# Start-up credits on the store-completion semaphores that gate reuse of the token, U and Toeplitz staging buffers

A Trainium2 kernel in raw Bass, reviewed for correctness before it was run.

## The reference

~~~python
import numpy as np
import jax
import jax.numpy as jnp
def _softmax(x, axis=-1):
    return jax.nn.softmax(x, axis=axis)
def _gelu(x):
    return jax.nn.gelu(x, approximate=True)
def _silu(x):
    return jax.nn.silu(x)
def _sigmoid(x):
    return jax.nn.sigmoid(x)
def _layernorm(x, axis=-1, eps=1e-05):
    m = jnp.mean(x, axis=axis, keepdims=True)
    v = jnp.var(x, axis=axis, keepdims=True)
    return (x - m) / jnp.sqrt(v + eps)
def _scatter_add(tgt, idx, src, axis=0):
    return tgt.at[idx].add(src)
def _segment_sum(src, seg, n):
    return jax.ops.segment_sum(src, seg, n)
kernel_name = 'mk_audio_tower_d1_tok_audfeat512_r4_4b8731'
def setup_inputs(seed: int=0):
    np.random.seed(seed)
    _w = jnp.asarray
    def _rec_inputs():
        import jax
        import jax.numpy as jnp
        _rk = jax.random.key(seed)
        x = -0.000125008 + 0.999885 * jax.random.normal(jax.random.fold_in(_rk, 1), (32, 375, 128), jnp.float32)
        return x
    x = _rec_inputs()
    def _L0_tok_setup():
        import jax, jax.numpy as jnp
        import numpy as np
        from jax import lax
        B, L, F, K = (32, 512, 128, 128)
        LOUT = L - K + 1
        key = jax.random.key(seed)
        k1, k2 = jax.random.split(key)
        x = jax.random.normal(k1, (B, L, F), dtype=jnp.float32)
        W = jax.random.normal(k2, (F, F), dtype=jnp.float32) / np.float32(np.sqrt(F))
        b = jnp.zeros((F,), dtype=jnp.float32)
        return {'x': x, 'W': W, 'b': b}
    _L0_tok_all = _L0_tok_setup()
    _L0_tok_in = {k: v for k, v in _L0_tok_all.items() if k in ('W', 'b')}
    del _L0_tok_all
    def _L0_attn_setup():
        import jax, jax.numpy as jnp
        import numpy as np
        NUM_HEADS = 8
        EMBED_DIM = 128
        EXPAND = 3
        RPE_DIM = 128
        RPE_LAYERS = 3
        B, N = (4, 512)
        D1 = EXPAND * EMBED_DIM // NUM_HEADS * NUM_HEADS
        HEAD_DIM = D1 // NUM_HEADS
        def srms(x):
            d = x.shape[-1]
            rms = jnp.linalg.norm(x, axis=-1, keepdims=True) * d ** (-0.5)
            return x / (rms + 1e-08)
        def rpe_net(idx, Wp, bp, Wl, bl, Wr, br):
            h = idx @ Wp.T + bp
            for i in range(Wl.shape[0]):
                h = jax.nn.relu(srms(h)) @ Wl[i].T + bl[i]
            return jax.nn.relu(srms(h)) @ Wr.T + br
        key = jax.random.key(seed)
        ks = jax.random.split(key, 12)
        s = 0.02
        return {'x': jax.random.normal(ks[0], (B, N, EMBED_DIM), jnp.float32), 'Wu': jax.random.normal(ks[1], (D1, EMBED_DIM), jnp.float32) * s, 'bu': jnp.zeros((D1,), jnp.float32), 'Wv': jax.random.normal(ks[2], (D1, EMBED_DIM), jnp.float32) * s, 'bv': jnp.zeros((D1,), jnp.float32), 'Wo': jax.random.normal(ks[3], (EMBED_DIM, D1), jnp.float32) * s, 'bo': jnp.zeros((EMBED_DIM,), jnp.float32), 'Wp': jax.random.normal(ks[4], (RPE_DIM, 1), jnp.float32) * s, 'bp': jax.random.normal(ks[5], (RPE_DIM,), jnp.float32) * s, 'Wl': jax.random.normal(ks[6], (RPE_LAYERS, RPE_DIM, RPE_DIM), jnp.float32) * s, 'bl': jax.random.normal(ks[7], (RPE_LAYERS, RPE_DIM), jnp.float32) * s, 'Wr': jax.random.normal(ks[8], (NUM_HEADS * HEAD_DIM, RPE_DIM), jnp.float32) * s, 'br': jax.random.normal(ks[9], (NUM_HEADS * HEAD_DIM,), jnp.float32) * s}
    _L0_attn_all = _L0_attn_setup()
    _L0_attn_in = {k: v for k, v in _L0_attn_all.items() if k in ('Wu', 'bu', 'Wv', 'bv', 'Wo', 'bo', 'Wp', 'bp', 'Wl', 'bl', 'Wr', 'br')}
    del _L0_attn_all
    def _L0_ffn_setup():
        import jax, jax.numpy as jnp
        import numpy as np
        D_MODEL = 128
        D_FF = 512
        NUM_EXPERTS = 8
        TOP_K = 2
        key = jax.random.key(seed)
        ks = jax.random.split(key, 8)
        B, S = (2, 1024)
        scale_in = 1.0 / np.sqrt(D_MODEL)
        scale_ff = 1.0 / np.sqrt(D_FF)
        x = jax.random.normal(ks[0], (B, S, D_MODEL), dtype=jnp.float32)
        Wg = jax.random.uniform(ks[1], (D_MODEL, NUM_EXPERTS), jnp.float32, -scale_in, scale_in)
        bg = jax.random.uniform(ks[2], (NUM_EXPERTS,), jnp.float32, -scale_in, scale_in)
        W1 = jax.random.uniform(ks[3], (NUM_EXPERTS, D_MODEL, D_FF), jnp.float32, -scale_in, scale_in)
        b1 = jax.random.uniform(ks[4], (NUM_EXPERTS, D_FF), jnp.float32, -scale_in, scale_in)
        W2 = jax.random.uniform(ks[5], (NUM_EXPERTS, D_FF, D_MODEL), jnp.float32, -scale_ff, scale_ff)
        b2 = jax.random.uniform(ks[6], (NUM_EXPERTS, D_MODEL), jnp.float32, -scale_ff, scale_ff)
        return {'x': x, 'Wg': Wg, 'bg': bg, 'W1': W1, 'b1': b1, 'W2': W2, 'b2': b2}
    _L0_ffn_all = _L0_ffn_setup()
    _L0_ffn_in = {k: v for k, v in _L0_ffn_all.items() if k in ('Wg', 'bg', 'W1', 'b1', 'W2', 'b2')}
    del _L0_ffn_all
    return {'x': x, 'L0_tok_W': _L0_tok_in['W'], 'L0_tok_b': _L0_tok_in['b'], 'L0_attn_Wu': _L0_attn_in['Wu'], 'L0_attn_bu': _L0_attn_in['bu'], 'L0_attn_Wv': _L0_attn_in['Wv'], 'L0_attn_bv': _L0_attn_in['bv'], 'L0_attn_Wo': _L0_attn_in['Wo'], 'L0_attn_bo': _L0_attn_in['bo'], 'L0_attn_Wp': _L0_attn_in['Wp'], 'L0_attn_bp': _L0_attn_in['bp'], 'L0_attn_Wl': _L0_attn_in['Wl'], 'L0_attn_bl': _L0_attn_in['bl'], 'L0_attn_Wr': _L0_attn_in['Wr'], 'L0_attn_br': _L0_attn_in['br'], 'L0_ffn_Wg': _L0_ffn_in['Wg'], 'L0_ffn_bg': _L0_ffn_in['bg'], 'L0_ffn_W1': _L0_ffn_in['W1'], 'L0_ffn_b1': _L0_ffn_in['b1'], 'L0_ffn_W2': _L0_ffn_in['W2'], 'L0_ffn_b2': _L0_ffn_in['b2']}
def reference(x, L0_tok_W, L0_tok_b, L0_attn_Wu, L0_attn_bu, L0_attn_Wv, L0_attn_bv, L0_attn_Wo, L0_attn_bo, L0_attn_Wp, L0_attn_bp, L0_attn_Wl, L0_attn_bl, L0_attn_Wr, L0_attn_br, L0_ffn_Wg, L0_ffn_bg, L0_ffn_W1, L0_ffn_b1, L0_ffn_W2, L0_ffn_b2):
    import jax
    import jax.numpy as jnp
    def _L0_tok_ref(x, W, b):
        import jax, jax.numpy as jnp
        import numpy as np
        from jax import lax
        B, L, F, K = (32, 512, 128, 128)
        LOUT = L - K + 1
        feat = lax.stop_gradient(x)[:, -1, :]
        tau = jax.nn.sigmoid((feat @ W.T + b) / 10.0 + -3.0)
        exps = jnp.arange(K, dtype=x.dtype)
        powers = tau[:, None, :] ** exps[None, :, None]
        den = powers.sum(axis=1)
        norm = lax.stop_gradient(1.0 / den)
        w = norm[:, None, :] * powers[:, ::-1, :]
        def conv_one(xb, wb):
            return lax.conv_general_dilated(xb[None], wb[:, None, :], (1,), 'VALID', dimension_numbers=('NWC', 'WIO', 'NWC'), feature_group_count=F)[0]
        return jax.vmap(conv_one)(x, w)
    def _L0_attn_ref(x, Wu, bu, Wv, bv, Wo, bo, Wp, bp, Wl, bl, Wr, br):
        import jax, jax.numpy as jnp
        import numpy as np
        NUM_HEADS = 8
        EMBED_DIM = 128
        EXPAND = 3
        RPE_DIM = 128
        RPE_LAYERS = 3
        B, N = (4, 512)
        D1 = EXPAND * EMBED_DIM // NUM_HEADS * NUM_HEADS
        HEAD_DIM = D1 // NUM_HEADS
        def srms(x):
            d = x.shape[-1]
            rms = jnp.linalg.norm(x, axis=-1, keepdims=True) * d ** (-0.5)
            return x / (rms + 1e-08)
        def rpe_net(idx, Wp, bp, Wl, bl, Wr, br):
            h = idx @ Wp.T + bp
            for i in range(Wl.shape[0]):
                h = jax.nn.relu(srms(h)) @ Wl[i].T + bl[i]
            return jax.nn.relu(srms(h)) @ Wr.T + br
        b, n, e = x.shape
        d1 = Wu.shape[0]
        hd = d1 // NUM_HEADS
        u = jax.nn.silu(x @ Wu.T + bu)
        v = jax.nn.silu(x @ Wv.T + bv)
        v = v.reshape(b, n, NUM_HEADS, hd).transpose(0, 2, 1, 3)
        pos = jnp.arange(1, n, dtype=x.dtype)
        zero = jnp.zeros((1,), x.dtype)
        idx = jnp.concatenate([zero, pos, zero, -pos[::-1]])[:, None]
        a = rpe_net(idx, Wp, bp, Wl, bl, Wr, br)
        a = a.reshape(2 * n, NUM_HEADS, hd).transpose(1, 0, 2)
        m = 2 * n
        y = jnp.fft.rfft(v, m, axis=2) * jnp.fft.rfft(a, m, axis=1)[None]
        out = jnp.fft.irfft(y, m, axis=2)[:, :, :n, :]
        out = out.transpose(0, 2, 1, 3).reshape(b, n, d1)
        return u * out @ Wo.T + bo
    def _L0_ffn_ref(x, Wg, bg, W1, b1, W2, b2):
        import jax, jax.numpy as jnp
        import numpy as np
        D_MODEL = 128
        D_FF = 512
        NUM_EXPERTS = 8
        TOP_K = 2
        B, S, D = x.shape
        xf = x.reshape(-1, D)
        gates = jax.nn.softmax(xf @ Wg + bg, axis=-1)
        topv, topi = jax.lax.top_k(gates, TOP_K)
        topv = topv / jnp.sum(topv, axis=-1, keepdims=True)
        combine = jnp.sum(jax.nn.one_hot(topi, NUM_EXPERTS, dtype=xf.dtype) * topv[..., None], axis=1)
        hidden = jax.nn.relu(jnp.einsum('td,edf->etf', xf, W1) + b1[:, None, :])
        eout = jnp.einsum('etf,efd->etd', hidden, W2) + b2[:, None, :]
        out = jnp.einsum('te,etd->td', combine, eout)
        return out.reshape(B, S, D)
    h = _L0_tok_ref(x, L0_tok_W, L0_tok_b)
    h = h + _L0_attn_ref(_layernorm(h, axis=-1), L0_attn_Wu, L0_attn_bu, L0_attn_Wv, L0_attn_bv, L0_attn_Wo, L0_attn_bo, L0_attn_Wp, L0_attn_bp, L0_attn_Wl, L0_attn_bl, L0_attn_Wr, L0_attn_br)
    h = h + _L0_ffn_ref(_layernorm(h, axis=-1), L0_ffn_Wg, L0_ffn_bg, L0_ffn_W1, L0_ffn_b1, L0_ffn_W2, L0_ffn_b2)
    return h
_drawn_inputs = setup_inputs
def setup_inputs(seed=0):
    import zlib
    import numpy as np
    out = dict(_drawn_inputs(seed))
    spreads = {'L0_tok_b': (0.0, 2.0),
     'L0_attn_bu': (0.0, 0.1),
     'L0_attn_bv': (0.0, 0.1),
     'L0_attn_bo': (0.0, 0.1)}
    factors = {'L0_tok_W': 4.245,
     'L0_attn_bp': 19.176,
     'L0_attn_br': 2.994,
     'L0_ffn_b1': 3.642,
     'L0_ffn_b2': 2.933}
    for name, (base, spread) in spreads.items():
        noise = np.random.default_rng([zlib.crc32(name.encode()), seed]).standard_normal(out[name].shape)
        drawn = base * np.exp(spread * noise) if base else spread * noise
        out[name] = jnp.asarray(drawn.astype(out[name].dtype))
    for name, factor in factors.items():
        out[name] = (out[name] * factor).astype(out[name].dtype)
    return out
~~~

## The kernel before

This version passed the check below.

Parts that the change does not touch are left out, as marked.

~~~python
from contextlib import ExitStack
import concourse.bass as bass
from concourse import mybir
F32 = mybir.dt.float32
F32R = mybir.dt.float32r
I32 = mybir.dt.int32
U32 = mybir.dt.uint32
ALU = mybir.AluOpType
ACT = mybir.ActivationFunctionType
P = 128
B, L, D = 32, 375, 128
K = 128
LO = L - K + 1
HALF = LO // 2
NB = 2
TOK = NB * LO
T = B // NB
PAIRS = T // 2
CH = 384
MC = CH // P
NE, FF = 8, 512
FC = FF // P
GROUPS = TOK // HALF
LN_EPS = 1e-5
SKEW = LO + HALF
LAGS = 2 * LO
M_TOK, M_L0, M_R, M_UVG, M_O, M_END = 0, 128, 512, 896, 1672, 2056
UVG = 2 * CH + NE
C_TOKB, C_WP, C_BP, C_BL, C_BR, C_BO, C_B2, C_END = 0, 1, 2, 3, 6, 9, 10, 18
def build(nc, x, feat, mats, cols, rows, b1, w1, w2, out):
    h_dram = nc.dram_tensor("h_dram", [T, P, TOK], F32).ap()
    xn_dram = nc.dram_tensor("xn_dram", [T, P, 2, TOK], F32).ap()
    u_dram = nc.dram_tensor("u_dram", [T, P, MC, TOK], F32).ap()
    lag_dram = nc.dram_tensor("lag_dram", [CH, LAGS], F32).ap()
    o_dram = nc.dram_tensor("o_dram", [CH, B, LO], F32).ap()
    comb_dram = nc.dram_tensor("comb_dram", [2, NE * GROUPS, HALF], F32).ap()
    with ExitStack() as ctx:
        def sem(name):
            return ctx.enter_context(nc.semaphore(name))
        def in_sbuf(stack):
            return lambda name, shape, dt=F32: stack.enter_context(nc.sbuf_tensor(name, shape, dt))
        bank = [ctx.enter_context(nc.psum_tensor(f"bank{i}", [P, 512], F32)) for i in range(8)]
# ... lines 43 to 56 left out
        V = eb("V", [HALF, 2, CH, B])
# ... lines 58 to 90 left out
        TR = 4
# ... lines 92 to 107 left out
        lnv2 = sb("lnv2", [P, TOK])
        y02 = sb("y02", [P, TOK])
        ys2 = sb("ys2", [P, TOK])
        nt2 = sb("nt2", [P, TOK])
        xn2 = sb("xn2", [P, TOK])
        hl3 = [sb(f"hl3{s}", [P, 2, TOK], F32R) for s in range(2)]
        lg = sb("lg", [HALF, GROUPS, NE])
        top = sb("top", [HALF, GROUPS, 8])
        topi = sb("topi", [HALF, GROUPS, 8], U32)
        topf = sb("topf", [HALF, GROUPS, 8])
        turn = sb("turn", [P, 1])
        gap = sb("gap", [HALF, GROUPS])
        ed = sb("ed", [HALF, GROUPS])
        es = sb("es", [HALF, GROUPS])
        pr = sb("pr", [HALF, 2, GROUPS])
        oh = sb("oh", [HALF, 2, GROUPS, NE])
        comb = sb("comb", [HALF, NE, GROUPS])
        cT = sb("cT", [NE * GROUPS, HALF])
        cb = [sb(f"cb{s}", [P, NE, TOK]) for s in range(2)]
        NR = 4
        hid_hi = [sb(f"hid_hi{r}", [P, TOK], F32R) for r in range(NR)]
        hid_lo = [sb(f"hid_lo{r}", [P, TOK], F32R) for r in range(NR)]
        scaled = [sb(f"scaled{r}", [P, TOK]) for r in range(2)]
        acc = [sb(f"acc{s}", [P, TOK]) for s in range(2)]
        mats_in, cols_in, feat_in = sem("mats_in"), sem("cols_in"), sem("feat_in")
        consts = sem("consts")
        iota_done = sem("iota_done")
        z_done, tau_done, coef_steps = sem("z_done"), sem("tau_done"), sem("coef_steps")
        fold_mm, fold_hi, fold_lo = sem("fold_mm"), sem("fold_hi"), sem("fold_lo")
        lag_h, lag_sq, lag_ms, lag_rms = sem("lag_h"), sem("lag_sq"), sem("lag_ms"), sem("lag_rms")
        lag_add, lag_inv, lag_g, lag_mm = sem("lag_add"), sem("lag_inv"), sem("lag_g"), sem("lag_mm")
        lag_out, lag_stored = sem("lag_out"), sem("lag_stored")
        x_in = [sem(f"x_in{s}") for s in range(2)]
        conv_steps, conv_done = sem("conv_steps"), sem("conv_done")
        h_done, xc_done, sq_done, var_done = sem("h_done"), sem("xc_done"), sem("sq_done"), sem("var_done")
        ln_done, y0_done, ys_done = sem("ln_done"), sem("y0_done"), sem("ys_done")
        nt_done, w_done, xn_done = sem("nt_done"), sem("w_done"), sem("xn_done")
        hi_done, lo_done = sem("hi_done"), sem("lo_done")
        stored1 = [sem(f"stored1{s}") for s in range(2)]
        xn_in = [sem(f"xn_in{s}") for s in range(2)]
        uv_mm, uv_act = sem("uv_mm"), sem("uv_act")
        u_stored = [sem(f"u_stored{s}") for s in range(2)]
        skew_in = [sem(f"skew_in{r}") for r in range(TR)]
        v_staged = sem("v_staged")
        toep_mm, toep_a, toep_v = sem("toep_mm"), sem("toep_a"), sem("toep_v")
        o_stored = [sem(f"o_stored{s}") for s in range(2)]
        wst_in = [sem(f"wst_in{s}") for s in range(4)]
        w1_mm, w_hi, w_lo = sem("w1_mm"), sem("w_hi"), sem("w_lo")
        uoh_in = [sem(f"uoh_in{s}") for s in range(2)]
        y_done, att_done, h2_done = sem("y_done"), sem("att_done"), sem("h2_done")
        xc2, sq2_done, var2, ln2, y0s, yss = (sem(n) for n in ("xc2", "sq2_done", "var2", "ln2", "y0s", "yss"))
        nt2_done, w2s, xn2_done, hi2, lo2 = (sem(n) for n in ("nt2_done", "w2s", "xn2_done", "hi2", "lo2"))
        gate_mm, gate_steps, gap_exp, comb_done, combT, cT_done = (
            sem(n) for n in ("gate_mm", "gate_steps", "gap_exp", "comb_done", "combT", "cT_done"))
        comb_stored = [sem(f"comb_stored{s}") for s in range(2)]
        cb_in = [sem(f"cb_in{s}") for s in range(2)]
        up_mm, hid_h, hid_l, down_mm = sem("up_mm"), sem("hid_h"), sem("hid_l"), sem("down_mm")
        scaled_done, added = sem("scaled_done"), sem("added")
        out_stored = [sem(f"out_stored{s}") for s in range(2)]
        H_CR, XN_CR, UV_CR, EV_CR = 4, 2, 7, 2
        def m(a, n):
            return mat_sb[:, a:a + n]
        def col(c):
            return col_sb[:, c:c + 1]
        block = ctx.enter_context(nc.Block())
        @block.sync
        def _(sp):
            sp.dma_start(mat_sb[:], mats).then_inc(mats_in, 16)
            sp.dma_start(col_sb[:], cols).then_inc(cols_in, 16)
            sp.dma_start(row_sb[:], rows).then_inc(cols_in, 16)
            sp.dma_start(featT[:], feat).then_inc(feat_in, 16)
            for s in range(2):
                sp.dma_start(xt[s][:], x[:, NB * s:NB * s + NB, :]).then_inc(x_in[s], 16)
            sp.wait_ge(lag_out, MC)
            sp.dma_start(lag_dram.rearrange("(m p) n -> p m n", p=P), lag_sb[:]).then_inc(lag_stored, 16)
            def tokens(i, more):
                for s in range(2):
                    t = 2 * i + s
                    if more:
                        sp.wait_ge(conv_done, 2 * t + 2)
                        sp.dma_start(xt[s][:], x[:, bass.ds(NB * (t + 2), NB), :]).then_inc(x_in[s], 16)
                for s in range(2):
                    t = 2 * i + s
                    sp.wait_ge(h_done, H_CR + 2 * t + 2)
                    sp.dma_start(h_dram[bass.ds(t, 1)].rearrange("a p n -> (a p) n"), ht[s][:]).then_inc(stored1[s], 16)
                    sp.wait_ge(hi_done, t + 1)
                    sp.wait_ge(lo_done, t + 1)
                    sp.dma_start(xn_dram[bass.ds(t, 1)].rearrange("a p k n -> (a p) k n"), hl1[s][:].bitcast(F32)).then_inc(stored1[s], 16)
            with sp.Fori(0, PAIRS - 1) as i:
                tokens(i, True)
            tokens(PAIRS - 1, False)
            for s in range(2):
                sp.wait_ge(stored1[s], 32 * PAIRS)
            for s in range(2):
                sp.dma_start(hl2[s][:].bitcast(F32), xn_dram[s]).then_inc(xn_in[s], 16)
            def project(i, more):
                for s in range(2):
                    t = 2 * i + s
                    sp.wait_ge(uv_act, UV_CR + 7 * t + 3)
                    sp.dma_start(u_dram[bass.ds(t, 1)].rearrange("a p m n -> (a p) m n"), ut[s][:]).then_inc(u_stored[s], 16)
                    if more:
                        sp.wait_ge(uv_mm, 7 * t + 7)
                        sp.dma_start(hl2[s][:].bitcast(F32), xn_dram[bass.ds(t + 2, 1)].rearrange("a p k n -> (a p) k n")
                                     ).then_inc(xn_in[s], 16)
            with sp.Fori(0, PAIRS - 1) as i:
                project(i, True)
            project(PAIRS - 1, False)
            sp.wait_ge(lag_stored, 16)
            def load_skew(g, r):
                c0 = 4 * g
                src = bass.AP(lag_dram.tensor, lag_dram.offset + c0 * LAGS, [[1, HALF], [LAGS, 4], [1, SKEW]])
                sp.dma_start(skew[r][:], src).then_inc(skew_in[r], 16)
            o_groups = o_dram.rearrange("(n q c) b l -> n (c b) q l", q=4, c=4)
            for r in range(TR):
                load_skew(r, r)
            def toeplitz(i, more):
                for k in range(2):
                    for r in range(TR):
                        if more or k == 0:
                            g = 8 * i + 4 * k + r
                            sp.wait_ge(toep_mm, g + 1)
                            load_skew(g + TR, r)
                    sp.wait_ge(toep_a, 4 * i + 2 * k + 2 + EV_CR)
                    sp.wait_ge(toep_v, 4 * i + 2 * k + 2 + EV_CR)
                    sp.dma_start(o_groups[bass.ds(2 * i + k, 1)].rearrange("a p q l -> (a p) q l"), ot[k][:]
                                 ).then_inc(o_stored[k], 16)
            with sp.Fori(0, 11) as i:
                toeplitz(i, True)
            toeplitz(11, False)
            for k in range(2):
                sp.wait_ge(o_stored[k], 16 * 12)
            for s in range(2):
                sp.wait_ge(u_stored[s], 16 * PAIRS)
            for e in range(NE):
                for k, w in enumerate((w1, w2)):
                    s = 2 * (e % 2) + k
                    if e >= 2:
                        sp.wait_ge(w_lo, 2 * (e - 2) + k + 1)
                    sp.dma_start(wst[s][:], w[:, e]).then_inc(wst_in[s], 16)
                    if k == 0:
                        sp.dma_start(bst[e % 2][:], b1[e:e + 1, :]).then_inc(wst_in[s], 16)
            def load_uoh(t, s):
                sp.dma_start(uu[s][:], u_dram[bass.ds(t, 1)].rearrange("a p m n -> (a p) m n")).then_inc(uoh_in[s], 16)
                for c in range(MC):
                    sp.dma_start(oo[s][:, c].rearrange("p (b l) -> p b l", b=NB),
                                 o_dram[P * c:P * c + P, bass.ds(NB * t, NB), :]).then_inc(uoh_in[s], 16)
                sp.dma_start(hh[s][:], h_dram[bass.ds(t, 1)].rearrange("a p n -> (a p) n")).then_inc(uoh_in[s], 16)
            def spread_comb(t, s, i):
                if not (isinstance(t, int) and t < 2):
                    sp.wait_ge(scaled_done, NE * (t - 1))
                sp.wait_ge(cT_done, t + 1)
                sp.dma_start(comb_dram[s], cT[:]).then_inc(comb_stored[s], 16)
                sp.wait_ge(comb_stored[s], 16 * i + 16)
                flat = bass.AP(comb_dram.tensor, comb_dram.offset + s * NE * TOK, [[0, P], [1, NE * TOK]])
                sp.dma_start(cb[s][:].rearrange("p e n -> p (e n)"), flat).then_inc(cb_in[s], 16)
            load_uoh(0, 0)
            load_uoh(1, 1)
            spread_comb(0, 0, 0)
            def tiles(i, prep_last, load):
                for s in range(2):
                    t = 2 * i + s
                    if load:
                        sp.wait_ge(att_done, t + 1)
                        sp.wait_ge(h2_done, t + 1)
                        load_uoh(t + 2, s)
                    if s == 0 or prep_last:
                        spread_comb(t + 1, 1 - s, i if s == 0 else i + 1)
                    sp.wait_ge(added, NE * t + NE)
                    sp.dma_start(out[:, bass.ds(t, 1), :].rearrange("p a n -> p (a n)"), acc[s][:]
                                 ).then_inc(out_stored[s], 16)
            tiles(0, True, True)
            with sp.Fori(1, PAIRS - 1) as i:
                tiles(i, True, True)
            tiles(PAIRS - 1, False, False)
            for s in range(2):
                sp.wait_ge(out_stored[s], 16 * PAIRS)
        @block.gpsimd
        def _(pool):
            pool.memset(mean_mat[:], 1.0 / D).then_inc(consts, 1)
            pool.memset(row_mean[:], 1.0 / D).then_inc(consts, 1)
            pool.memset(centre[:], -1.0 / D).then_inc(consts, 1)
            pool.memset(ident[:], 0.0).then_inc(consts, 1)
            pool.wait_ge(consts, 4)
            pool.affine_select(out=centre[:], in_=centre[:], compare_op=ALU.not_equal, fill=1.0 - 1.0 / D,
                               base=0, pattern=[[-1, P]], channel_multiplier=1).then_inc(consts, 1)
            pool.affine_select(out=ident[:], in_=ident[:], compare_op=ALU.not_equal, fill=1.0,
                               base=0, pattern=[[-1, P]], channel_multiplier=1).then_inc(consts, 1)
            pool.iota(idx_i[:], pattern=[[-1, LAGS]], base=LO - 1, channel_multiplier=0).then_inc(iota_done, 1)
            pool.iota(iota_i[:], pattern=[[0, GROUPS], [1, NE]], base=0, channel_multiplier=0).then_inc(iota_done, 1)
            pool.wait_ge(uv_act, UV_CR + 7 * T)
            def stage_v(i, first):
                for k in range(2):
# ... lines 300 to 322 left out
            for s in range(2):
                experts(s, s, 0, True, True)
            with pool.Fori(1, PAIRS - 1) as i:
                for s in range(2):
                    experts(2 * i + s, s, i, True, False)
            for s in range(2):
                experts(T - 2 + s, s, PAIRS - 1, s == 0, False)
        @block.tensor
        def _(pe):
# ... lines 332 to 340 left out
            HU = UVG // 2
# ... lines 342 to 356 left out
            def norm1(i):
                for s in range(2):
                    t = 2 * i + s
                    pe.wait_ge(h_done, H_CR + 2 * t + 2)
                    pe.wait_ge(xn_done, t + 1)
                    pe.matmul(bank[s][:, 0:TOK], centre[:], ht[s][:], start=True, stop=True).then_inc(xc_done, 1)
# ... lines 363 to 369 left out
            pe.wait_ge(lag_rms, 4)
            with pe.Fori(0, PAIRS) as i:
                norm1(i)
            pe.wait_ge(xn_done, XN_CR + T)
            pe.wait_ge(lag_out, MC)
            def project(i):
                for s in range(2):
# ... lines 377 to 383 left out
                    for q in range(GROUPS):
# ... lines 385 to 389 left out
                        pe.matmul(ps, tl, uvg_hi[:, CH:2 * CH], start=False, stop=True).then_inc(uv_mm, 1)
            with pe.Fori(0, PAIRS) as i:
                project(i)
            pe.wait_ge(uv_act, UV_CR + 7 * T)
            def toeplitz(i):
                for r in range(8):
# ... lines 396 to 407 left out
            with pe.Fori(0, 12) as i:
                toeplitz(i)
            pe.wait_ge(toep_a, EV_CR + 48)
            pe.wait_ge(toep_v, EV_CR + 48)
            for e in range(NE):
                pe.wait_ge(wst_in[2 * (e % 2)], 32 * (e // 2) + 32)
# ... lines 414 to 419 left out
            UP, DOWN, ATT, XC, VAR = (bank[0], bank[1], bank[2]), (bank[3], bank[4]), bank[5], bank[6], bank[7]
# ... lines 421 to 461 left out
            LAG = 2
# ... lines 463 to 469 left out
                        if k == 10:
                            prep_var(t + 1)
                        if k == 19:
                            prep_gate(t + 1, 1 - s)
                        if k == 25:
                            prep_turn(t + 1)
                    if k < NE * FC:
                        e, f = k // FC, k % FC
                        j = NE * FC * t + k
                        if not (isinstance(t, int) and t == 0 and k < 3):
                            pe.wait_ge(hid_l, j - 1 if k < 2 else j - 2)
                        split_product(UP[k % 3][:, 0:TOK], w1_hi[:, e, P * f:P * f + P], w1_lo[:, e, P * f:P * f + P],
                                      hl3[s][:, 0], hl3[s][:, 1], True, True).then_inc(up_mm, 1)
                    if k >= LAG:
                        down(t, k - LAG, s)
            prep_att(0, 0)
            prep_xc(0, 0)
            prep_var(0)
            prep_gate(0, 0)
            prep_turn(0)
            tile(0, 0, True)
            tile(1, 1, True)
            with pe.Fori(1, PAIRS - 1) as i:
                for s in range(2):
                    tile(2 * i + s, s, True)
            tile(T - 2, 0, True)
            tile(T - 1, 1, False)
        @block.scalar
        def _(act):
            act.sem_inc(h_done, H_CR)
            act.sem_inc(uv_act, UV_CR)
            act.sem_inc(toep_a, EV_CR)
            act.wait_ge(cols_in, 32)
            act.wait_ge(z_done, 1)
            act.wait_ge(coef_steps, 1)
            act.activation(coef[:, 0], bank[0][:, 0:B], ACT.Sigmoid, bias=tok_bias[:], scale=0.1).then_inc(tau_done, 1)
            HU = UVG // 2
            for k in range(2):
                act.wait_ge(fold_mm, k + 1)
                act.activation(uvg_hi[:, k * HU:(k + 1) * HU], bank[1 + k][:, 0:HU], ACT.Copy).then_inc(fold_hi, 1)
            act.wait_ge(iota_done, 3)
            act.activation(r_h[:], idx_f[:], ACT.Identity, bias=col(C_BP), scale=col(C_WP)).then_inc(lag_h, 1)
            for layer in range(4):
                act.wait_ge(lag_h, layer + 1)
                act.activation(r_sq[:], r_h[:], ACT.Square).then_inc(lag_sq, 1)
                act.wait_ge(lag_ms, layer + 1)
                act.activation(r_rms[:], bank[3][:, 0:LAGS], ACT.Sqrt).then_inc(lag_rms, 1)
                if layer < 3:
                    act.wait_ge(lag_mm, layer + 1)
                    act.activation(r_h[:], bank[4][:, 0:LAGS], ACT.Identity, bias=col(C_BL + layer)).then_inc(lag_h, 1)
                else:
                    for c in range(MC):
                        act.wait_ge(lag_mm, 4 + c)
                        act.activation(lag_sb[:, c], bank[5 + c][:, 0:LAGS], ACT.Identity, bias=col(C_BR + c)
                                       ).then_inc(lag_out, 1)
            def norm1(i):
                for s in range(2):
                    t = 2 * i + s
                    act.wait_ge(conv_done, 2 * t + 2)
                    act.wait_ge(stored1[s], 32 * i)
                    for b in range(NB):
                        act.activation(ht[s][:, LO * b:LO * b + LO], sc[s][:, b, K - 1:L], ACT.Copy,
                                       scale=tn[s][:, 2, b:b + 1]).then_inc(h_done, 1)
                for s in range(2):
                    t = 2 * i + s
                    act.wait_ge(xc_done, t + 1)
                    act.activation(sq1[s][:], bank[s][:, 0:TOK], ACT.Square).then_inc(sq_done, 1)
                for s in range(2):
                    t = 2 * i + s
                    act.wait_ge(var_done, t + 1)
                    act.wait_ge(xn_done, t + 1)
                    act.activation(lnv1[s][:], bank[2 + s][:, 0:TOK], ACT.Ln, bias=eps_col[:]).then_inc(ln_done, 1)
                    act.wait_ge(ln_done, t + 1)
                    act.activation(y01[s][:], lnv1[s][:], ACT.Exp, scale=-0.5).then_inc(y0_done, 1)
                    act.wait_ge(y0_done, t + 1)
                    act.activation(ys1[s][:], y01[s][:], ACT.Square).then_inc(ys_done, 1)
                for s in range(2):
                    t = 2 * i + s
                    act.wait_ge(xn_done, XN_CR + t + 1)
                    act.activation(hl1[s][:, 0], xn1[s][:], ACT.Copy, bias=1.0).then_inc(hi_done, 1)
            with act.Fori(0, PAIRS) as i:
                norm1(i)
            def project(i):
                for s in range(2):
                    t = 2 * i + s
                    act.wait_ge(u_stored[s], 16 * i)
                    for c in range(MC):
                        act.wait_ge(uv_mm, 7 * t + c + 1)
                        act.activation(ut[s][:, c], bank[c][:, 0:TOK], ACT.Silu).then_inc(uv_act, 1)
                    for q in range(GROUPS):
                        act.wait_ge(uv_mm, 7 * t + 4 + q)
                        act.activation(V[:, q % 2, :, bass.ds(NB * t + q // 2, 1)].rearrange("p c a -> p (c a)"),
                                       bank[3 + q][0:HALF, 0:CH], ACT.Silu).then_inc(uv_act, 1)
            with act.Fori(0, PAIRS) as i:
                project(i)
            def toeplitz(i):
                for r in range(0, 8, 2):
                    if r % 4 == 0:
                        act.wait_ge(o_stored[r // 4], 16 * i)
                    act.wait_ge(toep_mm, 8 * i + r + 1)
                    act.activation(ot[r // 4][:, r % 4, ::-1], bank[r % 4][:, 0:LO], ACT.Copy).then_inc(toep_a, 1)
            with act.Fori(0, 12) as i:
                toeplitz(i)
            for e in range(NE):
                act.wait_ge(w1_mm, e + 1)
                act.activation(w1_hi[:, e], bank[e % 2][:], ACT.Copy).then_inc(w_hi, 1)
                s = 2 * (e % 2) + 1
                act.wait_ge(wst_in[s], 16 * (e // 2) + 16)
                act.activation(w2_hi[:, e], wst[s][:], ACT.Copy).then_inc(w_hi, 1)
            ATT, XC, VAR = bank[5], bank[6], bank[7]
            def prep_sq(t):
                act.wait_ge(xc2, t + 1)
                act.activation(sq2[:], XC[:, 0:TOK], ACT.Square).then_inc(sq2_done, 1)
            def prep_rstd(t):
                act.wait_ge(var2, t + 1)
                act.activation(lnv2[:], VAR[:, 0:TOK], ACT.Ln, bias=eps_col[:]).then_inc(ln2, 1)
                act.wait_ge(ln2, t + 1)
                if not (isinstance(t, int) and t < 1):
                    act.wait_ge(xn2_done, t)
                act.activation(y02[:], lnv2[:], ACT.Exp, scale=-0.5).then_inc(y0s, 1)
                act.wait_ge(y0s, t + 1)
                act.activation(ys2[:], y02[:], ACT.Square).then_inc(yss, 1)
            def prep_hi(t, s):
                act.wait_ge(xn2_done, t + 1)
                if not (isinstance(t, int) and t < 2):
                    act.wait_ge(up_mm, NE * FC * (t - 1))
                act.activation(hl3[s][:, 0], xn2[:], ACT.Copy, bias=1.0).then_inc(hi2, 1)
            def prep_exp(t):
                act.wait_ge(gate_steps, 2 * t + 2)
                act.activation(ed[:], gap[:], ACT.Exp).then_inc(gap_exp, 1)
            def tile(t, s, prep):
                for k in range(NE * FC):
                    if prep:
                        if k == 9:
                            prep_sq(t + 1)
                        if k == 12:
                            prep_rstd(t + 1)
                        if k == 17:
                            prep_hi(t + 1, 1 - s)
                        if k == 23:
                            prep_exp(t + 1)
                    j = NE * FC * t + k
                    act.wait_ge(up_mm, j + 1)
                    if not (isinstance(t, int) and t == 0 and k < NR):
                        act.wait_ge(down_mm, j - NR + 1)
                    act.activation(hid_hi[k % NR][:], bank[k % 3][:, 0:TOK], ACT.Relu).then_inc(hid_h, 1)
            prep_sq(0)
            prep_rstd(0)
            prep_hi(0, 0)
            prep_exp(0)
            tile(0, 0, True)
            tile(1, 1, True)
            with act.Fori(1, PAIRS - 1) as i:
                for s in range(2):
                    tile(2 * i + s, s, True)
            tile(T - 2, 0, True)
            tile(T - 1, 1, False)
        @block.vector
        def _(dve):
            dve.sem_inc(xn_done, XN_CR)
            dve.sem_inc(toep_v, EV_CR)
            dve.memset(eps_col[:], LN_EPS)
            dve.wait_ge(cols_in, 32)
# ... lines 633 to 647 left out
                step(dve.scalar_tensor_tensor(den[:, j], pw[:, j], 1.0, den[:, j - 1], ALU.add, ALU.mult))
                step(dve.tensor_tensor(pw[:, j + 1], pw[:, j], pw[:, j], ALU.mult))
            step(dve.tensor_scalar(coef[:, 1], pw[:, 7], -1.0, None, ALU.mult))
            step(dve.reciprocal(coef[:, 2], den[:, 6]))
            HU = UVG // 2
            for k in range(2):
                dve.wait_ge(fold_hi, k + 1)
                dve.tensor_tensor(uvg_lo[:, k * HU:(k + 1) * HU], bank[1 + k][:, 0:HU],
                                  uvg_hi[:, k * HU:(k + 1) * HU].bitcast(F32), ALU.subtract).then_inc(fold_lo, 1)
            for layer in range(4):
                dve.wait_ge(lag_rms, layer + 1)
                dve.tensor_scalar(r_rms[:], r_rms[:], 1e-8, None, ALU.add).then_inc(lag_add, 1)
                dve.wait_ge(lag_add, layer + 1)
                dve.reciprocal(r_inv[:], r_rms[:]).then_inc(lag_inv, 1)
                dve.wait_ge(lag_inv, layer + 1)
                dve.scalar_tensor_tensor(r_g[:], r_h[:], 0.0, r_inv[:], ALU.max, ALU.mult).then_inc(lag_g, 1)
            def conv(i):
                for s in range(2):
                    t = 2 * i + s
                    dve.wait_ge(x_in[s], 16 * i + 16)
                    dve.wait_ge(h_done, 2 * t + 2)
                    dve.tensor_copy(tn[s][:], coef[:, :, bass.ds(NB * t, NB)]).then_inc(conv_steps, 1)
                    for b in range(NB):
                        if b == 0:
                            dve.wait_ge(conv_steps, 5 * t + 1)
                        dve.scalar_tensor_tensor(ee[s][:, b], xt[s][:, b, 0:LO - 1], tn[s][:, 1, b:b + 1],
                                                 xt[s][:, b, K:L], ALU.mult, ALU.add).then_inc(conv_steps, 1)
                        dve.tensor_tensor_scan(sc[s][:, b, 0:K], tn[s][:, 0, b:b + 1].to_broadcast([P, K]),
                                               xt[s][:, b, 0:K], 0.0, ALU.mult, ALU.add).then_inc(conv_steps, 1)
                    for b in range(NB):
                        dve.wait_ge(conv_steps, 5 * t + 3 + 2 * b)
                        dve.tensor_tensor_scan(sc[s][:, b, K:L], tn[s][:, 0, b:b + 1].to_broadcast([P, LO - 1]),
                                               ee[s][:, b], sc[s][:, b, K - 1:K], ALU.mult, ALU.add
                                               ).then_inc(conv_done, 1)
            def norm1(i):
                for s in range(2):
                    t = 2 * i + s
                    dve.wait_ge(ys_done, t + 1)
                    dve.scalar_tensor_tensor(nt1[s][:], bank[2 + s][:, 0:TOK], LN_EPS, ys1[s][:], ALU.add, ALU.mult
                                             ).then_inc(nt_done, 1)
                    dve.wait_ge(nt_done, t + 1)
                    dve.scalar_tensor_tensor(lnv1[s][:], nt1[s][:], -3.0, y01[s][:], ALU.add, ALU.mult
                                             ).then_inc(w_done, 1)
                    dve.wait_ge(w_done, t + 1)
                    dve.scalar_tensor_tensor(xn1[s][:], bank[s][:, 0:TOK], -0.5, lnv1[s][:], ALU.mult, ALU.mult
                                             ).then_inc(xn_done, 1)
                for s in range(2):
                    t = 2 * i + s
                    dve.wait_ge(hi_done, t + 1)
                    dve.scalar_tensor_tensor(hl1[s][:, 1], xn1[s][:], 1.0, hl1[s][:, 0].bitcast(F32),
                                             ALU.add, ALU.subtract).then_inc(lo_done, 1)
            conv(0)
            with dve.Fori(1, PAIRS) as i:
                conv(i)
                norm1(i - 1)
            norm1(PAIRS - 1)
            def toeplitz(i):
                for r in range(1, 8, 2):
                    if r % 4 == 1:
                        dve.wait_ge(o_stored[r // 4], 16 * i)
                    dve.wait_ge(toep_mm, 8 * i + r + 1)
                    dve.tensor_copy(ot[r // 4][:, r % 4, ::-1], bank[r % 4][:, 0:LO]).then_inc(toep_v, 1)
            with dve.Fori(0, 12) as i:
                toeplitz(i)
            for e in range(NE):
                dve.wait_ge(w_hi, 2 * e + 1)
                dve.tensor_tensor(w1_lo[:, e], bank[e % 2][:], w1_hi[:, e].bitcast(F32), ALU.subtract).then_inc(w_lo, 1)
                dve.wait_ge(w_hi, 2 * e + 2)
                dve.tensor_tensor(w2_lo[:, e], wst[2 * (e % 2) + 1][:], w2_hi[:, e].bitcast(F32), ALU.subtract
                                  ).then_inc(w_lo, 1)
            ATT, XC, VAR = bank[5], bank[6], bank[7]
            def prep_h2(t, s, i):
                dve.wait_ge(att_done, t + 1)
                dve.wait_ge(uoh_in[s], 80 * (i + 1))
                if not (isinstance(t, int) and t < 2):
                    dve.wait_ge(added, NE * (t - 2) + 1)
                dve.scalar_tensor_tensor(h2[s][:], ATT[:, 0:TOK], col(C_BO), hh[s][:], ALU.add, ALU.add
                                         ).then_inc(h2_done, 1)
            def prep_xn(t):
                dve.wait_ge(yss, t + 1)
                dve.scalar_tensor_tensor(nt2[:], VAR[:, 0:TOK], LN_EPS, ys2[:], ALU.add, ALU.mult).then_inc(nt2_done, 1)
                dve.wait_ge(nt2_done, t + 1)
                dve.scalar_tensor_tensor(nt2[:], nt2[:], -3.0, y02[:], ALU.add, ALU.mult).then_inc(w2s, 1)
                dve.wait_ge(w2s, t + 1)
                if not (isinstance(t, int) and t < 1):
                    dve.wait_ge(lo2, t)
                dve.scalar_tensor_tensor(xn2[:], XC[:, 0:TOK], -0.5, nt2[:], ALU.mult, ALU.mult).then_inc(xn2_done, 1)
            def prep_lo(t, s):
                dve.wait_ge(hi2, t + 1)
                dve.scalar_tensor_tensor(hl3[s][:, 1], xn2[:], 1.0, hl3[s][:, 0].bitcast(F32), ALU.add, ALU.subtract
                                         ).then_inc(lo2, 1)
            G_A = 2
            route_steps, top_steps = sem("route_steps"), sem("top_steps")
            def prep_top(t):
                dve.wait_ge(gate_mm, t + 1)
                dve.tensor_copy(lg[:], ATT[0:HALF, 0:NE * GROUPS].rearrange("p (g e) -> p g e", e=NE)
                                ).then_inc(gate_steps, 1)
                dve.wait_ge(gate_steps, G_A * t + 1)
                dve.memset(turn[:], 0.0)
                for g in range(GROUPS):
                    dve.max(top[:, g], lg[:, g]).then_inc(top_steps, 1)
                dve.wait_ge(top_steps, 8 * t + GROUPS)
                dve.memset(turn[:], 0.0)
                for g in range(GROUPS):
                    dve.max_index(topi[:, g], top[:, g], lg[:, g]).then_inc(top_steps, 1)
                dve.tensor_tensor(gap[:], top[:, :, 1], top[:, :, 0], ALU.subtract).then_inc(gate_steps, 1)
            def prep_comb(t):
                S = 8
                def bc(v):
                    return v.unsqueeze(2).to_broadcast([HALF, GROUPS, NE])
                dve.wait_ge(top_steps, 8 * t + 8)
                dve.tensor_copy(topf[:], topi[:]).then_inc(route_steps, 1)
                dve.wait_ge(gap_exp, t + 1)
                dve.tensor_scalar(es[:], ed[:], 1.0, None, ALU.add).then_inc(route_steps, 1)
                dve.wait_ge(route_steps, S * t + 2)
                dve.reciprocal(pr[:, 0], es[:]).then_inc(route_steps, 1)
                dve.wait_ge(route_steps, S * t + 3)
                dve.tensor_tensor(pr[:, 1], ed[:], pr[:, 0], ALU.mult).then_inc(route_steps, 1)
                for j in range(2):
# ... lines 767 to 817 left out
            tile(1, 1, 0, True)
            with dve.Fori(1, PAIRS - 1) as i:
                for s in range(2):
                    tile(2 * i + s, s, i, True)
            tile(T - 2, 0, PAIRS - 1, True)
            tile(T - 1, 1, PAIRS - 1, False)
def kernel(**inputs):
    import numpy as np
# ... lines 826 to 848 left out
    aps = [nc.dram_tensor(n, v.shape, mybir.dt.from_np(v.dtype), kind="ExternalInput").ap() for n, v in arrays.items()]
    out = nc.dram_tensor("out_t", [P, T, TOK], F32, kind="ExternalOutput").ap()
# ... lines 851 to 854 left out
~~~

## The change

The kernel already gives several engine semaphores a starting credit, so that loop waits can use one formula on every trip. This change extends the scheme to the store semaphores `stored1`, `u_stored` and `o_stored`. The sync engine adds `ST_CR` or `DMA_CR` once at its start, and every wait on these semaphores is raised by the same amount. The first trip of each loop then waits for a real, positive count, and later trips keep the same reuse distance as before.

~~~diff
--- before.py
+++ after.py
@@ -163,16 +163,20 @@
         cb_in = [sem(f"cb_in{s}") for s in range(2)]
         up_mm, hid_h, hid_l, down_mm = sem("up_mm"), sem("hid_h"), sem("hid_l"), sem("down_mm")
         scaled_done, added = sem("scaled_done"), sem("added")
         out_stored = [sem(f"out_stored{s}") for s in range(2)]
-        H_CR, XN_CR, UV_CR, EV_CR = 4, 2, 7, 2
+        H_CR, XN_CR, UV_CR, EV_CR, ST_CR, DMA_CR = 4, 2, 7, 2, 32, 16
         def m(a, n):
             return mat_sb[:, a:a + n]
         def col(c):
             return col_sb[:, c:c + 1]
         block = ctx.enter_context(nc.Block())
         @block.sync
         def _(sp):
+            for s in range(2):
+                sp.sem_inc(stored1[s], ST_CR)
+                sp.sem_inc(u_stored[s], DMA_CR)
+                sp.sem_inc(o_stored[s], DMA_CR)
             sp.dma_start(mat_sb[:], mats).then_inc(mats_in, 16)
             sp.dma_start(col_sb[:], cols).then_inc(cols_in, 16)
             sp.dma_start(row_sb[:], rows).then_inc(cols_in, 16)
             sp.dma_start(featT[:], feat).then_inc(feat_in, 16)
@@ -196,9 +200,9 @@
             with sp.Fori(0, PAIRS - 1) as i:
                 tokens(i, True)
             tokens(PAIRS - 1, False)
             for s in range(2):
-                sp.wait_ge(stored1[s], 32 * PAIRS)
+                sp.wait_ge(stored1[s], ST_CR + 32 * PAIRS)
             for s in range(2):
                 sp.dma_start(hl2[s][:].bitcast(F32), xn_dram[s]).then_inc(xn_in[s], 16)
             def project(i, more):
                 for s in range(2):
@@ -234,11 +238,11 @@
             with sp.Fori(0, 11) as i:
                 toeplitz(i, True)
             toeplitz(11, False)
             for k in range(2):
-                sp.wait_ge(o_stored[k], 16 * 12)
+                sp.wait_ge(o_stored[k], DMA_CR + 16 * 12)
             for s in range(2):
-                sp.wait_ge(u_stored[s], 16 * PAIRS)
+                sp.wait_ge(u_stored[s], DMA_CR + 16 * PAIRS)
             for e in range(NE):
                 for k, w in enumerate((w1, w2)):
                     s = 2 * (e % 2) + k
                     if e >= 2:
@@ -525,9 +529,9 @@
             def norm1(i):
                 for s in range(2):
                     t = 2 * i + s
                     act.wait_ge(conv_done, 2 * t + 2)
-                    act.wait_ge(stored1[s], 32 * i)
+                    act.wait_ge(stored1[s], 32 * i + ST_CR)
                     for b in range(NB):
                         act.activation(ht[s][:, LO * b:LO * b + LO], sc[s][:, b, K - 1:L], ACT.Copy,
                                        scale=tn[s][:, 2, b:b + 1]).then_inc(h_done, 1)
                 for s in range(2):
@@ -551,9 +555,9 @@
                 norm1(i)
             def project(i):
                 for s in range(2):
                     t = 2 * i + s
-                    act.wait_ge(u_stored[s], 16 * i)
+                    act.wait_ge(u_stored[s], 16 * i + DMA_CR)
                     for c in range(MC):
                         act.wait_ge(uv_mm, 7 * t + c + 1)
                         act.activation(ut[s][:, c], bank[c][:, 0:TOK], ACT.Silu).then_inc(uv_act, 1)
                     for q in range(GROUPS):
@@ -564,9 +568,9 @@
                 project(i)
             def toeplitz(i):
                 for r in range(0, 8, 2):
                     if r % 4 == 0:
-                        act.wait_ge(o_stored[r // 4], 16 * i)
+                        act.wait_ge(o_stored[r // 4], 16 * i + DMA_CR)
                     act.wait_ge(toep_mm, 8 * i + r + 1)
                     act.activation(ot[r // 4][:, r % 4, ::-1], bank[r % 4][:, 0:LO], ACT.Copy).then_inc(toep_a, 1)
             with act.Fori(0, 12) as i:
                 toeplitz(i)
@@ -703,9 +707,9 @@
             norm1(PAIRS - 1)
             def toeplitz(i):
                 for r in range(1, 8, 2):
                     if r % 4 == 1:
-                        dve.wait_ge(o_stored[r // 4], 16 * i)
+                        dve.wait_ge(o_stored[r // 4], 16 * i + DMA_CR)
                     dve.wait_ge(toep_mm, 8 * i + r + 1)
                     dve.tensor_copy(ot[r // 4][:, r % 4, ::-1], bank[r % 4][:, 0:LO]).then_inc(toep_v, 1)
             with dve.Fori(0, 12) as i:
                 toeplitz(i)
~~~

## The check

The check is the build for the chip, then a run in the instruction-level simulator with its race detector on. The run must end, and the outputs must be finite and agree with the reference within bounds. The ways it can end:

A. it passes
B. a data race: two accesses to the same memory (SBUF, PSUM or DRAM) that nothing orders, a PSUM bank conflict among them
C. a semaphore race: a wait that different increments can meet, or an increment or clear that is not ordered with a wait and can change what the wait sees
D. deadlock or hang: instructions wait on each other for ever, whether the build finds the cycle, the simulator stops, or the run times out
E. NaN or inf turns up in an output or on the way
F. wrong values: finite, but they differ from the reference by more than the check allows
G. a read of memory that was never written or still holds another tile's data, or an access out of bounds
H. the build refuses the kernel: no space, an operand or instruction that the hardware rules do not allow, or a check of the builder such as low-precision accumulation
I. the chip stops the program with an error

## The review, before the run

**Credit against wait, semaphore by semaphore.** T = 16 and PAIRS = 8. A credit that one wait does not carry would either free a buffer one trip early or block for ever, so each wait is counted.

- `stored1[s]`: the credit is 32 and each trip adds two stores of 16.
  - ACT waits for `32 * i + ST_CR`. Trip 0 needs 32, which the credit supplies. Trip 7 needs 256, and 32 + 7·32 = 256 after seven trips of stores.
  - SP's last wait is `ST_CR + 32 * PAIRS` = 288. SP runs 7 trips plus `tokens(PAIRS - 1, False)`, which gives 32 + 256 = 288.
- `u_stored[s]`: the credit is 16 and each trip adds 16.
  - ACT's trip 7 needs 128, and 16 + 112 = 128.
  - The last wait is 144, and 16 + 128 = 144.
- `o_stored[k]`: the credit is 16 and there are 12 trips of 16.
  - ACT and DVE both wait for `16 * i + DMA_CR`. Trip 11 needs 192, and 16 + 176 = 192.
  - The last wait is 208, and 16 + 192 = 208.

Every shown wait on the three semaphores moves by exactly its credit, so each demands the same stores as before. The excerpt omits some lines. The shown buffer paths give Pool, PE and the omitted DVE tail no reason to wait on these names: Pool and PE are gated by `uv_act`, `toep_*` and `uoh_in`. An omitted wait with the old threshold would now be loose by one trip.

**Can a different increment meet a wait?**
- On trip 0 ACT waits for `stored1` ≥ 32, and two DMA completions also sum to 32. They cannot stand in for the credit. The h store waits for `h_done` ≥ `H_CR + 2 * t + 2`, and ACT makes those increments after the wait. The xn store follows through `hi_done` and `lo_done`.
- On trip 1 the count of 64 needs the credit and both stores. The next h store is not issued until ACT has passed that wait.
- `u_stored` closes the same way through `uv_act` ≥ `UV_CR + 7 * t + 3`.
- `o_stored` has two waiting engines. SP's store needs both `toep_a` and `toep_v` at `4 * i + 2 * k + 2 + EV_CR`, so both engines have passed their trip-i wait before the next increment can exist.

**Order of the credit itself.** The six `sem_inc` calls are the first instructions of SP, which also issues every store that counts on these semaphores. SP program order puts the credit before each DMA. No wait precedes them on SP, so ACT and DVE cannot be stuck waiting for the credit.

**Buffers in flight.** `ht` and `hl1` are rewritten only after both stores of the previous trip. `ut` is rewritten after its one store, and `ot[k]` after its store. The DRAM reads of `xn_dram`, `o_dram` and `u_dram` still follow the full final counts, and so does `h_dram` through `stored1`.

**Build.** `ST_CR` and `DMA_CR` are bound before any closure uses them. `16 * i + DMA_CR` has the same form as the existing `16 * i + 16`. A count of 288 is below those already used: `up_mm` reaches 512 and `uoh_in` 640. `sem_inc` with a value above 1 is already used, as in `act.sem_inc(uv_act, UV_CR)`.

**Least trusted place.** `sp.sem_inc(stored1[s], ST_CR)` mixes a sequencer increment and DMA increments on one semaphore. The Trainium skill's "DMA: Bandwidth & Descriptors" advises that a DMA semaphore be dedicated and be 0 at its first DMA use. Here it starts at 32 or 16. The credits are multiples of 16, so waits stay on multiples of 16, and completion increments are additive. A refusal would need a builder or simulator check that enforces the advice, and nothing shown has one. The existing credits sit on semaphores fed by engines, so they do not settle this point.

**Untouched.** Shapes, access patterns, PSUM banks, dtypes, initialisation and arithmetic are unchanged from a version that passed.

Chances: A 0.80, B 0.03, C 0.07, D 0.03, E 0.005, F 0.01, G 0.01, H 0.04, I 0.005.

Forecast: A.

## The result

The version passed the check.

## Which parts matter

Each of these was run through the same check:

- the change without its part at lines 175 to 175 (from `sp.dma_start(mat_sb[:], mats).then_inc(mats_in, 16)`) of the kernel before: deadlocked ("DeadlockException: Deadlock detected! / simulate(): machine quiescent with 9 timeline(s) still parked — deadlock: /   core 0 I-3092: parked on SemWait { wait: SyncWait { sync_type: semaphore, id: 137, ant_name: Some("stored10"), wait_mode: sem_ge_reg, wait_value: None, wait_reg: Some("Activation_tmp_3089") }, receive_overhead_ns: 8 }")
- the change without its part at lines 200 to 240 (from `sp.wait_ge(stored1[s], 32 * PAIRS)`) of the kernel before: passed the check
- the change without its part at lines 568 to 707 (from `act.wait_ge(o_stored[r // 4], 16 * i)`) of the kernel before: failed with a data race ("RaceCondition: Single-core race (core 0) / WRITE(ot0) without proper synchronization with prior op READ(ot0) that updates o_stored0 to 32, but this WRITE only waited on o_stored0 >= 0. The prior op is SDMA packets on HWDGE queue of SP (qSPDynamicHW) engines 0,1,2,3,4,5,6,7,8,9,10,11,12,13,14,15 (#93 on engine 0). / Prior Instruction I-274 :  SP DMACopy out=[dt.float32@o_dram_set:R[SP_tmp_272][[248, 128], [31744, 4], [1, 248]], R64[SP_bcreg1_lo:SP_bcreg1_hi]] in=[dt.float32@ot0_set:[[992, 128], [248, 4], [1, 248]], R64[SP_bcreg1_lo:SP_bcreg1_hi]] queue=qS")

## Why

The change adds a constant to three pairs of semaphores and the same constant to every shown wait on them. It holds because each threshold still demands the same stores as before. T is 16 and `PAIRS` is 8.

**Credit present before the first wait.** `sp.sem_inc(stored1[s], ST_CR)` and its two companions stand first in SP's code, with no wait before them. The run without these increments shows they are needed: it deadlocked with the Activation engine parked on `stored10`, which is `stored1[0]`.

The cycle follows from code order. In ACT's `norm1`, `act.wait_ge(stored1[s], 32 * i + ST_CR)` stands before the activations that increment `h_done`. In SP's `tokens`, `sp.wait_ge(h_done, H_CR + 2 * t + 2)` stands before the store of `ht[s]` that would increment `stored1[s]`. With no credit, ACT on trip 0 needs 32 and finds 0. `h_done` is 4 from `H_CR`, and SP needs 6 for t = 0. Neither can move. The tool counts 9 parked timelines and the excerpt prints one of them. By the same count, a `stored1` credit of only 16 would also stop ACT on trip 0 (not run).

**`ot[k]` reuse.** ACT and DVE both write `ot[k]`, and SP's DMA reads it. The order comes from `act.wait_ge(o_stored[r // 4], 16 * i + DMA_CR)` and its DVE twin. The credit makes `o_stored[k]` 16, and the first store makes it 32. On trip 1 both waits need 32, so the first store must have finished.

The run that kept the credit and left these two waits at `16 * i` failed with a race. A write of `ot0` was not ordered after the read that "updates o_stored0 to 32". The old formula asks for 16 on trip 1, which the credit meets alone. The tool prints `o_stored0 >= 0` for the writer. The excerpt does not name the writing instruction or its trip, so the printed 0 against the counted 16 is not explained. Both are below 32.

**`ht[s]`, `hl1[s]` and `ut[s]` reuse.** The counts agree in the same way:
- On trip 7 ACT's `stored1` wait is 256, which is 32 plus seven trips of 32.
- On trip 7 its `u_stored` wait is 128, which is 16 plus seven stores.

The `stored1` wait left at its old value would let ACT run one trip ahead of the store. That slip was not run.

**No other increment stands in for a credit.** On trip 0 two DMA completions could also make 32 on `stored1[s]`, but SP issues the first of them only after ACT has passed the wait, through `h_done`. `uv_act` does this for `u_stored`. `toep_a` and `toep_v` together do it for `o_stored`.

**Final totals.** SP now waits for 288, 144 and 208, which are the full counts. With the old totals of 256, 128 and 192, the credit lets each wait pass with the last trip's stores still outstanding. That version nevertheless passed. So the check does not show that the raised totals are needed. Whether later waits, elapsed time or the detector's treatment of these DRAM accesses covered the gap is not settled. The counts still favour the raised totals.

## On a chip

The Trainium skill's "DMA: Bandwidth & Descriptors" says to dedicate a DMA semaphore and that it must be 0 at its first DMA use, and here six of them start at 32 or 16. The simulator accepted this; whether a chip run minds is not shown. The same page says two DMAs on one queue are not ordered by the queue.

## The review in hindsight

The forecast was right. The deciding step was the count of credit plus stores against each wait: 256 on trip 7 and 288 at the end for `stored1`, 128 and 144 for `u_stored`, 192 and 208 for `o_stored`. The second was the argument that no store can complete before its waiter has passed the trip's wait, which closed the semaphore race. The remark "No wait precedes them on SP" placed the credits correctly, and the deadlock without them confirms that they carry the first trip.

One sentence is loose: "A credit that one wait does not carry would either free a buffer one trip early or block for ever". A credit that a wait does not carry only loosens that wait; blocking comes from a wait raised without its credit. The runs show one of each, a race and a deadlock. They also show a third outcome that the sentence leaves out: the loosened final totals passed the check. The doubt about mixing a sequencer increment with DMA increments was fairly weighed and did not come true in the simulator.

## What to carry to other kernels

When a starting credit is added to a semaphore, list every wait on it, loop waits and final waits alike, and check that credit plus completed increments equals each threshold on the first and last trip. In this kernel the loop waits raised without the credit deadlocked, and the credit with the `o_stored` loop waits left unraised let a buffer be overwritten with no order after the store that reads it. A credit on a semaphore that DMAs increment also goes against the rule quoted above that it be 0 at its first DMA use, and the passing run does not show that a chip accepts it. Do not rely on the check to catch a final total left too low: here that variant passed, so the arithmetic has to be done by hand.
